# A conditioned transformer block with self-attention, cross-attention and an MLP

A Trainium2 kernel in raw Bass, and a series of changes to it. Each change is traced through the code, then its result is given.

The kernel pipelines 16 batch items over a loop of `t`, in which each engine runs sections A and B of 16 slots; `run` calls `slot(s)` and then the tasks that the engine's plan places at that slot. In each slot the tensor engine issues two scan matmuls, which the vector engine reduces to maxima, and two score matmuls, whose result the scalar engine exponentiates. Most other products rotate through `bank`: `counts` numbers each use in tensor-engine order, `take` waits until the previous user of that bank is emptied, and `full` makes a reader wait for `s_full` to pass the use's number. The weighted sums go through `pv_bank`, guarded by `s_pv` and `s_pt`. Named semaphores order all engines and the loads and stores of the sync engine.

## The inputs

The reference program's inputs, by name, type and shape:

~~~text
x: float32 [16, 256, 256]
cond_1024: float32 [16, 256]
ctx_1024: float32 [16, 256, 256]
L0_xcond_W_mod: float32 [256, 1536]
L0_xcond_b_mod: float32 [1536]
L0_xcond_W_qkv: float32 [256, 768]
L0_xcond_b_qkv: float32 [768]
L0_xcond_W_proj: float32 [256, 256]
L0_xcond_b_proj: float32 [256]
L0_xcond_W_qc: float32 [256, 256]
L0_xcond_b_qc: float32 [256]
L0_xcond_W_kvc: float32 [256, 512]
L0_xcond_b_kvc: float32 [512]
L0_xcond_W_cproj: float32 [256, 256]
L0_xcond_b_cproj: float32 [256]
L0_xcond_W_mlp1: float32 [256, 1024]
L0_xcond_b_mlp1: float32 [1024]
L0_xcond_W_mlp2: float32 [1024, 256]
L0_xcond_b_mlp2: float32 [256]
~~~

## The kernel

This version passes the check below. Parts that the changes do not touch are left out, as marked.

~~~python
import concourse.bass as bass
from concourse import mybir
from contextlib import ExitStack
fp32 = mybir.dt.float32
f32r = mybir.dt.float32r
ALU = mybir.AluOpType
ACT = mybir.ActivationFunctionType
AXIS = mybir.AxisListType
B, N, H, NH, MLP = 16, 256, 256, 16, 1024
HD = H // NH
CB = H // 128
NB = N // 128
FB = MLP // 128
PAIRS = NH // 2
EPS = 1e-6
SCALE = HD ** -0.5
HI, LO = 0, 1
NSCAN, NPV, NBANK = 2, 1, 3
FIRST, LAST = -1, B + 2
SP_PLAN = {
    "A": [("gate_a", 0, 1), ("gate_m", -3, 4), ("max_y1", -2, 8), ("x_in", 2, 9), ("k_x", 1, 10), ("q_y0", -1, 12),
          ("max_x0", 0, 13), ("q_x", 1, 15), ("q_y1", -1, 15)],
    "B": [("max_x1", 0, 0), ("c_in", 1, 1), ("max_y0", -1, 4), ("k_y", 0, 4), ("out", -3, 4)],
}
PE_PLAN = {
    "A": [("up0a", -3, 0), ("up0b", -3, 1), ("pv_x3", -1, 1), ("max_y1", -2, 1),
          ("v_xa", 0, 2), ("v_xb", 0, 2), ("T_x", 1, 3), ("up2a", -3, 3), ("up2b", -3, 4), ("out_xa", -1, 5),
          ("out_xb", -1, 5), ("k_xa", 1, 7), ("k_xb", 1, 7), ("pv_y0", -2, 7),
          ("T_y", -1, 8), ("max_x0", 0, 9), ("pv_y1", -2, 9), ("q_ya", -1, 9), ("q_yb", -1, 9), ("q_xa", 1, 12),
          ("q_xb", 1, 13), ("pv_y2", -2, 14)],
    "B": [("pv_y3", -2, 0), ("max_x1", 0, 0), ("v_ya", -1, 1), ("v_yb", -1, 1), ("down0a", -3, 1), ("down0b", -3, 3),
          ("T_c", 0, 3), ("out_ya", -2, 5), ("out_yb", -2, 5), ("pv_x0", 0, 5), ("k_ya", 0, 7), ("k_yb", 0, 7),
          ("max_y0", -1, 8), ("pv_x1", 0, 8), ("T_m", -2, 10), ("down1a", -3, 12), ("down1b", -3, 14),
          ("pv_x2", 0, 14)],
}
ACT_PLAN = {
    "A": [("up0", -3, 0), ("up1", -3, 0), ("max_y1", -2, 2), ("v_x", 0, 2), ("T_x", 1, 3), ("up2", -3, 5),
          ("k_x", 1, 6), ("up3", -3, 7), ("T_y", -1, 7), ("q_y", -1, 9), ("max_x0", 0, 9), ("q_x", 1, 13)],
    "B": [("max_x1", 0, 0), ("v_y", -1, 2), ("T_c", 0, 3), ("k_y", 0, 7), ("max_y0", -1, 8), ("T_m", -2, 12)],
}
DVE_PLAN = {
    "A": [("pt_x1", -1, 0), ("pn_x1", -1, 1), ("po_x1", -1, 3), ("stats_c", 0, 4), ("out_x", -1, 5),
          ("stats_y", -1, 5), ("norm_y", -1, 7), ("k_x", 1, 7), ("T_y", -1, 8), ("pt_y0", -2, 8), ("q_y", -1, 10),
          ("pn_y0", -2, 15), ("q_x", 1, 15), ("po_y0", -2, 15)],
    "B": [("pt_y1", -2, 1), ("pn_y1", -2, 1), ("po_y1", -2, 3), ("down0", -3, 3), ("T_c", 0, 4), ("out_y", -2, 5),
          ("stats_m", -2, 5), ("k_y", 0, 8), ("pt_x0", 0, 10), ("pn_x0", 0, 12), ("down1", -3, 13),
          ("stats_x", 2, 15), ("po_x0", 0, 15)],
}
POOL_PLAN = {
    "A": [("gate", -1, 0), ("norm_x", 1, 3), ("T_x", 1, 4), ("x2_bias", -3, 4), ("x_bias", 0, 5), ("root_y", -1, 15)],
    "B": [("norm_c", 0, 0), ("sum0", -3, 6), ("norm_m", -2, 6), ("T_m", -2, 10), ("sum1", -3, 11),
          ("x1_bias", -1, 13)],
}
BANKED = {"up0", "up1", "up2", "up3", "max_x0", "max_x1", "max_y0", "max_y1", "out_x", "out_y", "T_c", "T_y", "T_x",
          "T_m", "k_x", "q_x", "k_y", "q_y", "v_x", "v_y", "down0", "down1"}
DUET = {"up0": ("up0", "up1"), "up2": ("up2", "up3")}
HALVED = BANKED - {"T_c", "T_y", "T_x", "T_m", "max_x0", "max_x1", "max_y0", "max_y1"}
def within(b):
    return 0 <= b < B
def counts():
    use, scans, scores, groups, n = {}, {}, {}, {}, [0, 0, 0, 0]
    filled = []
    for t in range(FIRST, LAST + 1):
        for letter, scan, attend in (("A", ("x", t), ("y", t - 2)), ("B", ("y", t - 1), ("x", t))):
            if within(scan[1]):
                scans[scan] = n[1]
                n[1] += NH
            if within(attend[1]):
                scores[attend] = n[2]
                n[2] += NH
            for name, shift, _ in PE_PLAN[letter]:
                if not within(t + shift):
                    continue
                stage = name[:-1] if name[:-1] in HALVED else name
                for stage in DUET.get(stage, (stage,)):
                    if stage in BANKED and name[-1] != "b":
                        use[stage, t + shift] = n[0]
                        n[0] += 1
                    if stage in BANKED and name[-1] != "a":
                        filled.append(use[stage, t + shift])
                if name[:2] == "pv":
                    assert n[3] == scores[name[3], t + shift] // 4 + int(name[4])
                    groups[name, t + shift] = n[3]
                    n[3] += 1
    assert filled == list(range(n[0]))
    return use, scans, scores, groups
USE, SCANS, SCORES, GROUPS = counts()
USER = {n: stage for stage, n in USE.items()}
def build(nc, x, ctx_in, cond, bias, rows_in, bv_rows, wm1, wm2, wqk, wvx, wqc, wkvc, wo, wup, wdown, out):
    def head_of(half, g, j):
        return (2 * (2 * half + g) + j // 2) + PAIRS * (j % 2)
    def wait(eng, sem, value):
        if value > 0:
            eng.wait_ge(sem, value)
    es = ExitStack()
    with es:
        def sb(name, shape, dt=fp32):
            return es.enter_context(nc.sbuf_tensor(name, shape, dt))
        def sem(name):
            return es.enter_context(nc.semaphore(name))
        def dram(name, shape, dt=fp32):
            return nc.dram_tensor(name, shape, dt, kind="Internal").ap()
        W = sb("W", [128, 2, 5120], f32r)
        def weight(start, blocks, cols):
            return [W[:, part, start:start + blocks * cols].rearrange("p (c n) -> p c n", c=blocks)
                    for part in (HI, LO)]
        w_qk = weight(0, CB, 2 * H)
        w_v = weight(1024, CB, H)
        w_qc = weight(1536, CB, H)
        w_kvc = weight(2048, CB, 2 * H)
        w_up = weight(3072, CB, MLP)
        w_down = sb("w_down", [128, FB, H])
        w_out = {s: sb(f"w_out_{s}", [128, 2, H]) for s in "xy"}
        w_gated = sb("w_gated", [128, 2, H])
        QS = {"x": [sb(f"QS_x{i}", [128, PAIRS, N], f32r) for i in range(2)],
              "y": [sb("QS_y", [128, PAIRS, N], f32r)] * 2}
        KS = {s: [sb(f"KS_{s}{i}", [128, PAIRS, N], f32r) for i in range(2)] for s in "xy"}
        SQ = {s: sb(f"SQ_{s}", [128, 2, 2, N], f32r) for s in "xy"}
        SK = sb("SK", [128, 2, 2, N], f32r)
        V = {s: sb(f"V_{s}", [128, NB, NH, 32]) for s in "xy"}
        P = sb("P", [128, 8, NB, N])
        xT = {k: sb(f"xT_{k}", [128, 2, CB, N], f32r) for k in "xyc"}
        xT["m"] = xT["y"]
        xn = {k: sb(f"xn_{k}", [128, NB, H]) for k in "xy"}
        xn["c"], xn["m"] = xn["x"], xn["y"]
        xm = sb("xm", [128, CB, N])
        HH = sb("HH", [128, FB, N])
        x_in = [sb(f"x_in{i}", [128, NB, H]) for i in range(2)]
# ... lines 129 to 135 left out
        PT = sb("PT", [128, 2, 8, 32])
        PN = sb("PN", [128, 8, 2, HD])
        OT = sb("OT", [128, 2, N])
        rsum = sb("rsum", [128, 2, 8])
        MX = {s: sb(f"MX_{s}", [128, 2, NB, 2, PAIRS // 2], f32r) for s in "xy"}
        MT = [sb(f"MT{i}", [PAIRS, N], f32r) for i in range(2)]
# ... lines 142 to 150 left out
        gate_a = sb("gate_a", [128, 2, H])
        gate_m = sb("gate_m", [128, 2, H])
        silu = sb("silu", [128, 4, CB * B])
        mod_all = sb("mod_all", [128, B, 8])
        bv = sb("bv", [128, 2, 2, B])
        flat_P = P[:, :, :, :].rearrange("p a b c -> p (a b c)")
        raw_m1 = flat_P[:, 0:1024].rearrange("p (c n) -> p c n", c=CB)
        raw_m2 = flat_P[:, 1024:3072].rearrange("p (c n) -> p c n", c=CB)
        raw_qk = flat_P[:, 3072:4096]
        flat_V = V["y"][:, :, :, :].rearrange("p a h d -> p (a h d)")
        raw_v, raw_qc, raw_kvc = flat_V[:, 0:512], flat_V[:, 512:1024], flat_P[:, 0:1024]
        raw_up = HH[:, :, :].rearrange("p a b -> p (a b)")
        rows = HH[0:B, 0:5, :]
        d_gate = dram("d_gate", (B, 4 * H))
        d_c = dram("d_c", (1, H))
        scan_bank = [es.enter_context(nc.psum_tensor(f"scan{i}", [128, 512], fp32)) for i in range(NSCAN)]
        score_bank = [es.enter_context(nc.psum_tensor(f"score{i}", [128, 512], fp32)) for i in range(2)]
        pv_bank = [es.enter_context(nc.psum_tensor(f"pv{i}", [128, 512], fp32)) for i in range(NPV)]
        bank = [es.enter_context(nc.psum_tensor(f"bank{i}", [128, 512], fp32)) for i in range(NBANK)]
        s_ident = sem("s_ident")
        s_ones = sem("s_ones")
        s_cond = sem("s_cond")
        s_bias = sem("s_bias")
        s_rows = sem("s_rows")
        s_wm = [sem(f"s_wm{i}") for i in range(2)]
        s_raw = [sem(f"s_raw{i}") for i in range(5)]
        s_wout = sem("s_wout")
        s_wdown = sem("s_wdown")
        s_whi = sem("s_whi")
        s_wlo = sem("s_wlo")
        s_exp0 = sem("s_exp0")
        s_silu = sem("s_silu")
        s_mod = sem("s_mod")
        s_modC = sem("s_modC")
        s_rowsC = sem("s_rowsC")
        s_gateD = sem("s_gateD")
        s_bc = sem("s_bc")
        s_x, s_c = [sem(f"s_x_in{i}") for i in range(2)], sem("s_c")
        s_gate_a, s_gate_m = sem("s_gate_a"), sem("s_gate_m")
        s_out = sem("s_out")
        s_load = {k: sem(f"s_load_{k}") for k in ("q_x", "k_x", "q_y0", "q_y1", "k_y")}
        s_row = {s: [sem(f"s_row_{s}{i}") for i in range(2)] for s in "xy"}
        s_full = sem("s_full")
        s_hi = {k: sem(f"s_hi_{k}") for k in ("T_y", "T_c", "q_x", "k_x", "q_y", "k_y")}
        s_lo = {k: sem(f"s_lo_{k}") for k in ("q_x", "k_x", "q_y", "k_y")}
        s_xm = {k: sem(f"s_xm_{k}") for k in "xm"}
        s_xT_hi = {k: sem(f"s_xT_hi_{k}") for k in "xm"}
        s_xT = {k: sem(f"s_xT_{k}") for k in "xycm"}
        s_V = {s: sem(f"s_V_{s}") for s in "xy"}
        s_MT = {s: [sem(f"s_MT_{s}{i}") for i in range(2)] for s in "xy"}
        s_HH = sem("s_HH")
        s_duet = sem("s_duet")
        s_scan_full, s_scan_done = sem("s_scan_full"), sem("s_scan_done")
        s_score_full, s_exp = sem("s_score_full"), sem("s_exp")
        s_pv, s_pt, s_rc, s_pn, s_OT = sem("s_pv"), sem("s_pt"), sem("s_rc"), sem("s_pn"), sem("s_OT")
        s_stats = {k: sem(f"s_stats_{k}") for k in "xycm"}
        s_mv = {k: sem(f"s_mv_{k}") for k in "xycm"}
        s_ve = {k: sem(f"s_ve_{k}") for k in "xycm"}
        s_rstd = {k: sem(f"s_rstd_{k}") for k in "xycm"}
        s_xn = {k: sem(f"s_xn_{k}") for k in "xycm"}
        s_x_bias, s_x1, s_x1_bias, s_x2, s_x2_bias = (sem(n) for n in ("s_x_bias", "s_x1", "s_x1_bias", "s_x2",
                                                                      "s_x2_bias"))
        s_gated = sem("s_gated")
        s_y = [sem(f"s_y{a}") for a in range(NB)]
        s_sum = [sem(f"s_sum{a}") for a in range(NB)]
        block = es.enter_context(nc.Block())
        MODC, QXC, KXC, QYC, KYC, MLPC = 0, 12, 14, 16, 18, 20
        PARTS = ((HI, HI), (HI, LO), (LO, HI))
        RAW = ((raw_qk, 0), (raw_v, 1024), (raw_qc, 1536), (raw_kvc, 2048), (raw_up, 3072))
        LOADS = 6 * 16
        def full(eng, name, b):
            n = USE[name, b]
            eng.wait_ge(s_full, n + 1)
            return bank[n % NBANK]
        def emptied(name, b):
            kind, s = name[:2], name[2:]
            if kind == "up":
                return s_HH, FB // 2 * b + int(s) + 1
            if kind == "ma":
                return s_MT[name[4]][int(name[5])], b + 1
            if kind == "do":
                return s_y[int(name[4])], b + 1
            return {"T_x": s_xm["x"], "T_m": s_xm["m"], "T_y": s_xT["y"], "T_c": s_xT["c"], "v_x": s_V["x"],
                    "v_y": s_V["y"], "out_x": s_x1, "out_y": s_x2, **s_lo}[name], b + 1
        def run(plan, letter, t, slot, tasks):
            for s in range(NH):
                slot(s)
                for name, shift, at in plan[letter]:
                    if at == s and within(t + shift):
                        tasks[name](t + shift)
        def half_index(s, b, half):
            return GROUPS[f"pv_{s}{2 * half}", b] // 2
        @block.sync
        def _(sp):
# ... lines 245 to 248 left out
            sp.dma_start(raw_m2, wm2).then_inc(s_wm[1], 16)
            sp.dma_start(rows, rows_in).then_inc(s_rows, 16)
            for i, s in enumerate("xy"):
                sp.dma_start(w_out[s][:, :, :], wo[i]).then_inc(s_wout, 16)
# ... lines 253 to 283 left out
            def maxima(s, half, b):
                sp.wait_ge(s_MT[s][half], b + 1)
                sp.dma_start(QS[s][b % 2][3 * HD:3 * HD + 65:64, 4 * half:4 * half + 4, :].bitcast(fp32),
                             MT[half][:, :].bitcast(fp32)).then_inc(s_row[s][half], 16)
            def load_gate_a(b):
                if b > 0:
                    sp.wait_ge(s_gated, b)
                    sp.wait_ge(s_x_bias, b)
                sp.dma_start(gate_a[:, :, :], d_gate[b:b + 1, 0:2 * H].rearrange("a (k n) -> a k n", k=2)
                             .to_broadcast([128, 2, H])).then_inc(s_gate_a, 16)
            def load_gate_m(b):
                if b > 0:
                    sp.wait_ge(s_y[1], b)
                    sp.wait_ge(s_x2_bias, b)
                sp.dma_start(gate_m[:, :, :], d_gate[b:b + 1, 2 * H:4 * H].rearrange("a (k n) -> a k n", k=2)
                             .to_broadcast([128, 2, H])).then_inc(s_gate_m, 16)
            def load_x(b):
                if b == 0:
                    return
                if b >= 2:
                    sp.wait_ge(s_x_bias, b - 1)
                    sp.wait_ge(s_xn["x"], b - 1)
                sp.dma_start(x_in[b % 2][:, :, :], x[b].rearrange("(a p) c -> p a c", p=128)).then_inc(s_x[b % 2], 16)
            def load_c(b):
                if b == 0:
                    return
                sp.wait_ge(s_xn["c"], b)
                sp.dma_start(c_in[:, :, :], ctx_in[b].rearrange("(a p) c -> p a c", p=128)).then_inc(s_c, 16)
            def store(b):
                for a in range(NB):
                    sp.wait_ge(s_sum[a], b + 1)
                sp.dma_start(out[b].rearrange("(a p) c -> p a c", p=128), y[:, :, :]).then_inc(s_out, 16)
# ... lines 316 to 324 left out
            for t in range(FIRST, LAST + 1):
                if t == 0:
                    sp.dma_start(w_down[:, :, :], wdown).then_inc(s_wdown, 16)
                    sp.wait_ge(s_rowsC, 2)
                    sp.dma_start(d_gate.rearrange("b (k n) -> b k n", k=4), rows[:, 0:4, :]).then_inc(s_gateD, 16)
                    sp.dma_start(d_c.rearrange("a (k n) -> a k n", k=1), rows[0:1, 4:5, :]).then_inc(s_gateD, 16)
                    sp.wait_ge(s_gateD, 32)
                    sp.dma_start(raw_up, wup).then_inc(s_raw[4], 16)
# ... lines 333 to 338 left out
        def _(pool):
# ... lines 340 to 346 left out
            def root(k, b):
                pool.wait_ge(s_mv[k], b + 1)
                nc.gpsimd.tensor_tensor(var_eps[k][:, :], mv[k][:, :, 1], eps[:, :], ALU.add).then_inc(s_ve[k], 1)
                pool.wait_ge(s_ve[k], b + 1)
                nc.gpsimd.tensor_tensor(rstd[k][:, :], var_eps[k][:, :], minus_half[:, :],
                                        ALU.pow).then_inc(s_rstd[k], 1)
# ... lines 353 to 365 left out
            def split(k, b):
# ... lines 367 to 369 left out
                else:
                    pool.wait_ge(s_lo["q_y"], min(b + 2, B))
                nc.gpsimd.tensor_copy(xT[k][:, HI, :, :], xm[:, :, :]).then_inc(s_xT_hi[k], 1)
                pool.wait_ge(s_xT_hi[k], b + 1)
                nc.gpsimd.tensor_tensor(xT[k][:, LO, :, :], xm[:, :, :], xT[k][:, HI, :, :].bitcast(fp32),
                                        ALU.subtract).then_inc(s_xT[k], 1)
            def gate(b):
                if b == 0:
                    pool.wait_ge(s_wout, 16 * 3)
                pool.wait_ge(s_gate_a, 16 * (b + 1))
                wait(pool, s_x1, b)
                nc.gpsimd.tensor_tensor(w_gated[:, :, :], w_out["x"][:, :, :],
                                        gate_a[:, 0:1, :].to_broadcast([128, 2, H]), ALU.mult).then_inc(s_gated, 1)
            def biased_x(b):
                pool.wait_ge(s_gate_a, 16 * (b + 1))
                pool.wait_ge(s_x[b % 2], 16 * (b // 2 + 1))
                wait(pool, s_x1, b)
                nc.gpsimd.tensor_tensor(x_bias[:, :, :], x_in[b % 2][:, :, :],
                                        gate_a[:, 1:2, :].to_broadcast([128, NB, H]), ALU.add).then_inc(s_x_bias, 1)
            def biased_x1(b):
                if b == 0:
                    pool.wait_ge(s_bc, 16)
                pool.wait_ge(s_x1, b + 1)
                wait(pool, s_x2, b)
                nc.gpsimd.tensor_tensor(x1_bias[:, :, :], x1[:, :, :],
                                        bc_c[:, :].unsqueeze(1).to_broadcast([128, NB, H]),
                                        ALU.add).then_inc(s_x1_bias, 1)
            def biased_x2(b):
                pool.wait_ge(s_gate_m, 16 * (b + 1))
                pool.wait_ge(s_x2, b + 1)
                for a in range(NB):
                    wait(pool, s_sum[a], b)
                nc.gpsimd.tensor_tensor(x2_bias[:, :, :], x2[:, :, :],
                                        gate_m[:, 1:2, :].to_broadcast([128, NB, H]), ALU.add).then_inc(s_x2_bias, 1)
            def total(a, b):
                pool.wait_ge(s_y[a], b + 1)
                pool.wait_ge(s_x2_bias, b + 1)
                nc.gpsimd.tensor_tensor(y[:, a, :], y[:, a, :], x2_bias[:, a, :], ALU.add).then_inc(s_sum[a], 1)
# ... lines 408 to 417 left out
            for t in range(FIRST, LAST + 1):
                run(POOL_PLAN, "A", t, lambda s: None, tasks)
                run(POOL_PLAN, "B", t, lambda s: None, tasks)
                if t == -1:
# ... lines 422 to 427 left out
                    last.then_inc(s_ones, 1)
        @block.tensor
        def _(pe):
            def modulation(part, to, blocks, raw):
                for k, blk in enumerate(blocks):
                    for c in range(CB):
                        last = nc.tensor.matmul(to[:, k * B:(k + 1) * B], raw[:, c, blk * 128:(blk + 1) * 128],
                                                silu[:, 3, c * B:(c + 1) * B], start=(c == 0), stop=(c == CB - 1))
                last.then_inc(s_mod, 1)
            def gates():
                pe.wait_ge(s_modC, 1)
                for i, c0 in enumerate((0, 3 * H)):
                    for c in range(CB):
                        nc.tensor.matmul(score_bank[0][0:B, i * H:(i + 1) * H], silu[:, 3, c * B:(c + 1) * B],
                                         raw_m2[:, c, c0:c0 + H], start=(c == 0), stop=(c == CB - 1))
                pe.wait_ge(s_wout, 16 * 3)
                for i, s in enumerate("xy"):
                    for half in range(2):
                        last = nc.tensor.matmul(pv_bank[0][0:B, i * H:(i + 1) * H], bv[:, i, half, :],
                                                w_out[s][:, half, :], start=(half == 0), stop=(half == 1))
                last.then_inc(s_mod, 1)
            def take(name, b):
                n = USE[name, b]
                if n >= NBANK:
                    pe.wait_ge(*emptied(*USER[n - NBANK]))
                return bank[n % NBANK]
            def transposes(name, k, b):
                pe.wait_ge(s_xn[k], b + 1)
                to = take(name, b)
                for c in range(CB):
                    for a in range(NB):
                        last = nc.tensor.transpose(to[:, c * N + a * 128:c * N + (a + 1) * 128],
                                                   xn[k][:, a, c * 128:(c + 1) * 128], ident[:, :])
                last.then_inc(s_full, 1)
            def halves(name, f):
                def first(b):
                    f(b, 0, take(name, b))
                def second(b):
                    f(b, 1, bank[USE[name, b] % NBANK]).then_inc(s_full, 1)
                return {name + "a": first, name + "b": second}
            def columns(w, k, blk, b, i, to):
                pe.wait_ge(s_xT[k], b + 1)
                n = 0
                for c in range(CB):
                    for p, q in PARTS:
                        last = nc.tensor.matmul(to[:, i * N:(i + 1) * N],
                                                w[p][:, c, (blk + i) * 128:(blk + i + 1) * 128],
                                                xT[k][:, q, c, :], start=(n == 0), stop=(n == 3 * CB - 1))
                        n += 1
                return last
            def duet(name, w, k, blk):
                first, second = DUET[name]
                def rows(to, start, lo, b, opens):
                    n = 0
                    for i in range(2):
                        for c in range(CB):
                            for p, q in PARTS:
                                col = (start + i) * 128
                                yield nc.tensor.matmul(to[:, i * N:(i + 1) * N], w[p][lo:lo + 64, c, col:col + 128],
                                                       xT[k][lo:lo + 64, q, c, :], start=opens and n == 0,
                                                       stop=not opens and n % (3 * CB) == 3 * CB - 1,
                                                       skip_group_check=True)
                                n += 1
                def begin(b):
                    pe.wait_ge(s_xT[k], b + 1)
                    to = [take(first, b), take(second, b)]
                    for last in zip(rows(to[0], blk, 0, b, True), rows(to[1], blk + 2, 64, b, True)):
                        pass
                    last[1].then_inc(s_duet, 1)
                def end(b):
                    to = [bank[USE[first, b] % NBANK], bank[USE[second, b] % NBANK]]
                    pe.wait_ge(s_duet, 2 * b + (2 if name == "up2" else 1))
                    for last in zip(rows(to[0], blk, 64, b, False), rows(to[1], blk + 2, 0, b, False)):
                        pass
                    last[0].then_inc(s_full, 1)
                    last[1].then_inc(s_full, 1)
                return {name + "a": begin, name + "b": end}
            def values(w, c0, k, b, a, to):
                n = 0
                for c in range(CB):
                    for p, q in PARTS:
                        last = nc.tensor.matmul(to[:, a * H:(a + 1) * H], xT[k][:, p, c, a * 128:(a + 1) * 128],
                                                w[q][:, c, c0:c0 + H], start=(n == 0), stop=(n == 3 * CB - 1))
                        n += 1
                return last
            def maxima(s, half, b):
                pe.wait_ge(s_scan_done, SCANS[s, b] + PAIRS * (half + 1))
                to = take(f"max_{s}{half}", b)
                for a in range(NB):
                    last = nc.tensor.transpose(to[0:PAIRS, a * 128:(a + 1) * 128],
                                               MX[s][:, half, a, :, :].rearrange("p b c -> p (b c)").bitcast(fp32),
                                               ident[:, :])
                last.then_inc(s_full, 1)
            def outputs(s, b, a, to):
                if s == "x":
                    pe.wait_ge(s_gated, b + 1)
                pe.wait_ge(s_OT, half_index(s, b, 1) + 1)
                w = w_gated if s == "x" else w_out["y"]
                for half in range(2):
                    last = nc.tensor.matmul(to[:, a * H:(a + 1) * H], OT[:, half, a * 128:(a + 1) * 128],
                                            w[:, half, :], start=(half == 0), stop=(half == 1))
                return last
            def down(a, b, part, to):
                if b == 0:
                    pe.wait_ge(s_wdown, 16)
                pe.wait_ge(s_HH, FB // 2 * (b + 1))
                for c in range(part * FB // 2, (part + 1) * FB // 2):
                    last = nc.tensor.matmul(to[:, 0:H], HH[:, c, a * 128:(a + 1) * 128], w_down[:, c, :],
                                            start=(c == 0), stop=(c == FB - 1))
                return last
            def weighted(s, grp, b):
                half, g = divmod(grp, 2)
                pe.wait_ge(s_exp, SCORES[s, b] + 4 * grp + 4)
                if grp == 0:
                    pe.wait_ge(s_V[s], b + 1)
                if g == 0:
                    wait(pe, s_pt, half_index(s, b, half) - NPV + 1)
                for kb in range(NB):
                    for j in range(4):
                        last = nc.tensor.matmul(
                            pv_bank[half % NPV][32 * j:32 * j + 32, g * N:(g + 1) * N],
                            V[s][:, kb, head_of(half, g, j), :],
                            P[:, (4 * grp + j) % 8, kb, :], start=(kb == 0), stop=(kb == NB - 1))
                last.then_inc(s_pv, 1)
            tasks = {
                **{f"pv_{s}{g}": lambda b, s=s, g=g: weighted(s, g, b) for s in "xy" for g in range(4)},
                **{f"max_{s}{h}": lambda b, s=s, h=h: maxima(s, h, b) for s in "xy" for h in range(2)},
                **{f"T_{k}": lambda b, k=k: transposes(f"T_{k}", k, b) for k in "xycm"},
                **duet("up0", w_up, "m", 0),
                **duet("up2", w_up, "m", 4),
                **halves("q_x", lambda b, i, to: columns(w_qk, "x", 0, b, i, to)),
                **halves("k_x", lambda b, i, to: columns(w_qk, "x", 2, b, i, to)),
                **halves("q_y", lambda b, i, to: columns(w_qc, "y", 0, b, i, to)),
                **halves("k_y", lambda b, i, to: columns(w_kvc, "c", 0, b, i, to)),
                **halves("v_x", lambda b, i, to: values(w_v, 0, "x", b, i, to)),
                **halves("v_y", lambda b, i, to: values(w_kvc, H, "c", b, i, to)),
                **halves("out_x", lambda b, i, to: outputs("x", b, i, to)),
                **halves("out_y", lambda b, i, to: outputs("y", b, i, to)),
                **halves("down0", lambda b, i, to: down(0, b, i, to)),
                **halves("down1", lambda b, i, to: down(1, b, i, to)),
            }
            def section(letter, t, s1, b1, s2, b2):
                scans, scores = SCANS.get((s1, b1)), SCORES.get((s2, b2))
                def slot(s):
                    p, par = divmod(s, 2)
                    if scans is not None and s == 0:
                        pe.wait_ge(s_load["k_" + s1], LOADS * (b1 + 1))
                    if scans is not None and s1 == "x" and s == 0:
                        pe.wait_ge(s_load["q_x"], LOADS * (b1 + 1))
                    if scans is not None and s1 == "y" and s % PAIRS == 0:
                        pe.wait_ge(s_load[f"q_y{s // PAIRS}"], LOADS * (b1 + 1))
                    if scores is not None and s % PAIRS == 0:
                        pe.wait_ge(s_row[s2][s // PAIRS], 16 * (b2 + 1))
                    for i in range(NB):
                        if scans is not None:
                            n, row = scans + s, 64 * (1 - par)
                            if i == 0:
                                wait(pe, s_scan_done, n - NSCAN + 1)
                            scanned = nc.tensor.matmul(
                                scan_bank[n % NSCAN][:, i * N:(i + 1) * N],
                                QS[s1][b1 % 2][row:row + 3 * HD, p, i * 128:(i + 1) * 128],
                                KS[s1][b1 % 2][row:row + 3 * HD, p, :], start=True, stop=True)
                            if i == NB - 1:
                                scanned.then_inc(s_scan_full, 1)
                        if scores is not None:
                            row = 64 * par
                            if i == 0:
                                wait(pe, s_exp, scores + s - 1)
                            scored = nc.tensor.matmul(
                                score_bank[s % 2][:, i * N:(i + 1) * N],
                                KS[s2][b2 % 2][row:row + 3 * HD + 1, p, i * 128:(i + 1) * 128],
                                QS[s2][b2 % 2][row:row + 3 * HD + 1, p, :], start=True, stop=True)
                            if i == NB - 1:
                                scored.then_inc(s_score_full, 1)
                run(PE_PLAN, letter, t, slot, tasks)
            pe.wait_ge(s_ident, 1)
            pe.wait_ge(s_wm[0], 16)
            pe.wait_ge(s_silu, 4)
            modulation(0, score_bank[0], (0, 1, 2, 3), raw_m1)
            for t in range(FIRST, LAST + 1):
                if t == -1:
                    pe.wait_ge(s_wlo, 1)
                if t == 0:
                    pe.wait_ge(s_wlo, 4)
                if t == 3:
                    pe.wait_ge(s_wlo, 5)
                section("A", t, "x", t, "y", t - 2)
                if t == 0:
                    pe.wait_ge(s_rowsC, 1)
                section("B", t, "y", t - 1, "x", t)
                if t == -1:
                    pe.wait_ge(s_wm[1], 16)
                    modulation(1, score_bank[1], (2, 3, 4, 5), raw_m2)
                    gates()
        @block.scalar
        def _(act):
# ... lines 624 to 627 left out
            def split_weight(i):
                src, start = RAW[i]
                act.wait_ge(s_raw[i], 16)
                dst = W[:, HI, start:start + src.shape[1]]
                nc.scalar.activation(dst, src, ACT.Copy).then_inc(s_whi, 1)
            def copied(name, k, b):
                if k == "y":
                    wait(act, s_HH, FB // 2 * (b - 1))
                else:
                    wait(act, s_V["y"], b)
                src = full(act, name, b)
                nc.scalar.activation(xT[k][:, HI, :, :].rearrange("p c n -> p (c n)"), src[:, :],
                                     ACT.Copy).then_inc(s_hi[name], 1)
            def modulated(name, k, col, b):
                if k == "x":
                    wait(act, s_xT["m"], b - 3)
                else:
                    act.wait_ge(s_xT["x"], min(b + 4, B))
                src = full(act, name, b)
                for c in range(CB):
# ... lines 648 to 650 left out
                last.then_inc(s_xm[k], 1)
            def projected(name, dst, col, b):
                if name == "k_x":
                    wait(act, s_load["k_y"], LOADS * (b - 1))
# ... lines 655 to 666 left out
            def up(u, b):
                src = full(act, f"up{u}", b)
                for i in range(2):
                    col = MLPC + 2 * u + i
                    last = nc.scalar.activation(HH[:, 2 * u + i, :], src[:, i * N:(i + 1) * N],
                                                ACT.Gelu_apprx_tanh, bias=bias_cols[:, col:col + 1])
                last.then_inc(s_HH, 1)
            def values(s, b):
                if b == 0:
                    act.wait_ge(s_ones, 4 if s == "x" else 5)
                if b > 0:
                    act.wait_ge(s_pv, GROUPS[f"pv_{s}3", b - 1] + 1)
                src = full(act, f"v_{s}", b)
                nc.scalar.activation(V[s][:, :, :, 0:HD],
                                     src[:, :].rearrange("p (a h d) -> p a h d", a=NB, d=HD), ACT.Copy)\
                    .then_inc(s_V[s], 1)
            def maxima(s, half, b):
                if s == "x":
                    wait(act, s_row["y"][half], 16 * (b - 1))
                else:
                    act.wait_ge(s_row["x"][half], 16 * min(b + 2, B))
                src = full(act, f"max_{s}{half}", b)
                nc.scalar.activation(MT[half][:, :], src[0:PAIRS, 0:N], ACT.Copy).then_inc(s_MT[s][half], 1)
# ... lines 690 to 733 left out
        def _(dve):
# ... lines 735 to 751 left out
            def norm_y(b):
                dve.wait_ge(s_rstd["y"], b + 1)
                wait(dve, s_xm["m"], b - 1)
                for a in range(NB):
                    last = nc.vector.tensor_scalar(xn["y"][:, a, :], x1[:, a, :], mv["y"][:, a, 0:1],
                                                   rstd["y"][:, a:a + 1], ALU.subtract, ALU.mult)
                last.then_inc(s_xn["y"], 1)
            def split_copied(name, k, b):
                src = full(dve, name, b)
                dve.wait_ge(s_hi[name], b + 1)
                nc.vector.tensor_tensor(xT[k][:, LO, :, :].rearrange("p c n -> p (c n)"), src[:, :],
                                        xT[k][:, HI, :, :].rearrange("p c n -> p (c n)").bitcast(fp32),
                                        ALU.subtract).then_inc(s_xT[k], 1)
            def projected(name, dst, col, b):
                src = full(dve, name, b)
                dve.wait_ge(s_hi[name], b + 1)
                for i in range(2):
                    last = nc.vector.scalar_tensor_tensor(
                        out=dst[:, LO, i, :], in0=src[:, i * N:(i + 1) * N], scalar=bias_cols[:, col + i:col + i + 1],
                        in1=dst[:, HI, i, :].bitcast(fp32), op0=ALU.add, op1=ALU.subtract)
                last.then_inc(s_lo[name], 1)
            def turned(s, half, b):
                m = half_index(s, b, half)
                dve.wait_ge(s_pv, 2 * m + 2)
                nc.vector.transpose(PT[:, :, :, :].rearrange("p a b c -> p (a b c)"), pv_bank[half % NPV][:, :])\
                    .then_inc(s_pt, 1)
# ... lines 778 to 785 left out
            def returned(s, half, b):
                m = half_index(s, b, half)
                if s == "x" and b >= 2:
                    dve.wait_ge(s_full, USE["out_y", b - 2] + 1)
                if s == "y" and b + 1 < B:
                    dve.wait_ge(s_full, USE["out_x", b + 1] + 1)
                dve.wait_ge(s_pn, m + 1)
                nc.vector.transpose(OT[:, half, :], PN[:, :, :, :].rearrange("p a b c -> p (a b c)"))\
                    .then_inc(s_OT, 1)
            def out_x(b):
                dve.wait_ge(s_x_bias, b + 1)
                wait(dve, s_x1_bias, b)
                wait(dve, s_xn["y"], b)
                src = full(dve, "out_x", b)
                nc.vector.tensor_tensor(x1[:, :, :].rearrange("p a c -> p (a c)"), src[:, :],
                                        x_bias[:, :, :].rearrange("p a c -> p (a c)"), ALU.add).then_inc(s_x1, 1)
            def out_y(b):
                dve.wait_ge(s_x1_bias, b + 1)
                wait(dve, s_x2_bias, b)
                wait(dve, s_xn["m"], b)
                src = full(dve, "out_y", b)
                nc.vector.tensor_tensor(x2[:, :, :].rearrange("p a c -> p (a c)"), src[:, :],
                                        x1_bias[:, :, :].rearrange("p a c -> p (a c)"), ALU.add).then_inc(s_x2, 1)
            def down(a, b):
                if a == 0:
                    wait(dve, s_out, 16 * b)
                    dve.wait_ge(s_gate_m, 16 * (b + 1))
                src = full(dve, f"down{a}", b)
                nc.vector.tensor_tensor(y[:, a, :], src[:, 0:H], gate_m[:, 0, :], ALU.mult).then_inc(s_y[a], 1)
# ... lines 815 to 833 left out
            def section(letter, t, s1, b1):
                scans = SCANS.get((s1, b1))
                def slot(s):
# ... lines 837 to 842 left out
                    nc.vector.tensor_reduce(MX[s1][:, half, :, par, p],
                                            scan_bank[n % NSCAN][:, :].rearrange("p (a n) -> p a n", a=NB),
                                            AXIS.X, ALU.max, negate=True).then_inc(s_scan_done, 1)
                run(DVE_PLAN, letter, t, slot, tasks)
            def split_weight(i):
                src, start = RAW[i]
                cols = slice(start, start + src.shape[1])
                dve.wait_ge(s_whi, i + 1)
                nc.vector.tensor_tensor(W[:, LO, cols], src,
                                        W[:, HI, cols].bitcast(fp32), ALU.subtract).then_inc(s_wlo, 1)
            def modulation(part, src):
                dve.wait_ge(s_mod, part + 1)
                for k in range(4):
                    blk = 6 * part + k
                    last = nc.vector.tensor_scalar(mod_all[:, :, 4 * part + k], src[:, k * B:(k + 1) * B],
                                                   bias_cols[:, blk:blk + 1], float(k // 2), ALU.add, ALU.add)
                last.then_inc(s_modC, 1)
            def gates():
# ... lines 861 to 868 left out
                nc.vector.tensor_tensor(rows[:, 1, :], rows[:, 1, :], rows[:, 0, :], ALU.mult)
                nc.vector.tensor_tensor(rows[:, 3, :], rows[:, 3, :], rows[:, 2, :], ALU.mult).then_inc(s_rowsC, 1)
            dve.wait_ge(s_exp0, 1)
            nc.vector.tensor_scalar_add(silu[:, 2, :], silu[:, 1, :], 1.0).then_inc(s_silu, 1)
# ... lines 873 to 891 left out
def kernel(**inputs):
# ... lines 893 to 895 left out
    def of(name):
        return np.asarray(inputs["L0_xcond_" + name], dtype=np.float32)
    def folded(w):
        return w.reshape(-1, 128, w.shape[-1]).transpose(1, 0, 2)
    def by_channel(w):
        return w.reshape(*w.shape[:-1], 2, PAIRS, HD).swapaxes(-1, -2).reshape(w.shape)
    def by_half(w):
        return w.reshape(*w.shape[:-1], 2, 2, PAIRS // 2, HD).swapaxes(-1, -2).reshape(w.shape)
    def by_tile(rows):
        out = np.zeros((128, 2, rows.shape[-1]), np.float32)
        for half in range(2):
            for g in range(2):
                for j in range(4):
                    head = (2 * (2 * half + g) + j // 2) + PAIRS * (j % 2)
                    out[32 * j + HD * g:32 * j + HD * (g + 1), half] = rows[head * HD:(head + 1) * HD]
        return out
# ... lines 912 to 936 left out
    for name, a in laid.items():
        a = np.ascontiguousarray(a, dtype=np.float32)
        arrays["in_" + name] = a
        args.append(nc.dram_tensor("in_" + name, a.shape, mybir.dt.from_np(a.dtype), kind="ExternalInput").ap())
    args.append(nc.dram_tensor("out_x", (B, N, H), fp32, kind="ExternalOutput").ap())
# ... lines 942 to 945 left out
~~~

## The check

Each version is built for the chip and then run in the instruction-level simulator with its race detector on. The run must end, and the outputs must be finite and agree with the reference within bounds. A version can fail by a data race (a PSUM bank conflict among them), a semaphore race, a deadlock, NaN or inf, wrong values, a read of memory that it has not written, or a refusal by the build. The simulator fills memory that was never written with NaN and refuses most reads of bytes that still belong to an earlier tile.

## Change 1, to the kernel above

~~~diff
--- before.py
+++ after.py
@@ -15,7 +15,7 @@
 EPS = 1e-6
 SCALE = HD ** -0.5
 HI, LO = 0, 1
-NSCAN, NPV, NBANK = 2, 1, 3
+NSCAN, NPV, NBANK = 2, 2, 2
 FIRST, LAST = -1, B + 2
 SP_PLAN = {
     "A": [("gate_a", 0, 1), ("gate_m", -3, 4), ("max_y1", -2, 8), ("x_in", 2, 9), ("k_x", 1, 10), ("q_y0", -1, 12),
@@ -23,9 +23,9 @@
     "B": [("max_x1", 0, 0), ("c_in", 1, 1), ("max_y0", -1, 4), ("k_y", 0, 4), ("out", -3, 4)],
 }
 PE_PLAN = {
-    "A": [("up0a", -3, 0), ("up0b", -3, 1), ("pv_x3", -1, 1), ("max_y1", -2, 1),
-          ("v_xa", 0, 2), ("v_xb", 0, 2), ("T_x", 1, 3), ("up2a", -3, 3), ("up2b", -3, 4), ("out_xa", -1, 5),
-          ("out_xb", -1, 5), ("k_xa", 1, 7), ("k_xb", 1, 7), ("pv_y0", -2, 7),
+    "A": [("up0a", -3, 0), ("up1a", -3, 0), ("up0b", -3, 0), ("up1b", -3, 0), ("pv_x3", -1, 1), ("max_y1", -2, 1),
+          ("v_xa", 0, 2), ("v_xb", 0, 2), ("T_x", 1, 3), ("up2a", -3, 3), ("up2b", -3, 5), ("out_xa", -1, 5),
+          ("out_xb", -1, 5), ("k_xa", 1, 7), ("k_xb", 1, 7), ("up3a", -3, 7), ("up3b", -3, 7), ("pv_y0", -2, 7),
           ("T_y", -1, 8), ("max_x0", 0, 9), ("pv_y1", -2, 9), ("q_ya", -1, 9), ("q_yb", -1, 9), ("q_xa", 1, 12),
           ("q_xb", 1, 13), ("pv_y2", -2, 14)],
     "B": [("pv_y3", -2, 0), ("max_x1", 0, 0), ("v_ya", -1, 1), ("v_yb", -1, 1), ("down0a", -3, 1), ("down0b", -3, 3),
@@ -53,7 +53,6 @@
 }
 BANKED = {"up0", "up1", "up2", "up3", "max_x0", "max_x1", "max_y0", "max_y1", "out_x", "out_y", "T_c", "T_y", "T_x",
           "T_m", "k_x", "q_x", "k_y", "q_y", "v_x", "v_y", "down0", "down1"}
-DUET = {"up0": ("up0", "up1"), "up2": ("up2", "up3")}
 HALVED = BANKED - {"T_c", "T_y", "T_x", "T_m", "max_x0", "max_x1", "max_y0", "max_y1"}
 def within(b):
     return 0 <= b < B
@@ -72,12 +71,11 @@
                 if not within(t + shift):
                     continue
                 stage = name[:-1] if name[:-1] in HALVED else name
-                for stage in DUET.get(stage, (stage,)):
-                    if stage in BANKED and name[-1] != "b":
-                        use[stage, t + shift] = n[0]
-                        n[0] += 1
-                    if stage in BANKED and name[-1] != "a":
-                        filled.append(use[stage, t + shift])
+                if stage in BANKED and name[-1] != "b":
+                    use[stage, t + shift] = n[0]
+                    n[0] += 1
+                if stage in BANKED and name[-1] != "a":
+                    filled.append(use[stage, t + shift])
                 if name[:2] == "pv":
                     assert n[3] == scores[name[3], t + shift] // 4 + int(name[4])
                     groups[name, t + shift] = n[3]
@@ -199,7 +197,6 @@
         s_V = {s: sem(f"s_V_{s}") for s in "xy"}
         s_MT = {s: [sem(f"s_MT_{s}{i}") for i in range(2)] for s in "xy"}
         s_HH = sem("s_HH")
-        s_duet = sem("s_duet")
         s_scan_full, s_scan_done = sem("s_scan_full"), sem("s_scan_done")
         s_score_full, s_exp = sem("s_score_full"), sem("s_exp")
         s_pv, s_pt, s_rc, s_pn, s_OT = sem("s_pv"), sem("s_pt"), sem("s_rc"), sem("s_pn"), sem("s_OT")
@@ -475,33 +472,6 @@
                                                 xT[k][:, q, c, :], start=(n == 0), stop=(n == 3 * CB - 1))
                         n += 1
                 return last
-            def duet(name, w, k, blk):
-                first, second = DUET[name]
-                def rows(to, start, lo, b, opens):
-                    n = 0
-                    for i in range(2):
-                        for c in range(CB):
-                            for p, q in PARTS:
-                                col = (start + i) * 128
-                                yield nc.tensor.matmul(to[:, i * N:(i + 1) * N], w[p][lo:lo + 64, c, col:col + 128],
-                                                       xT[k][lo:lo + 64, q, c, :], start=opens and n == 0,
-                                                       stop=not opens and n % (3 * CB) == 3 * CB - 1,
-                                                       skip_group_check=True)
-                                n += 1
-                def begin(b):
-                    pe.wait_ge(s_xT[k], b + 1)
-                    to = [take(first, b), take(second, b)]
-                    for last in zip(rows(to[0], blk, 0, b, True), rows(to[1], blk + 2, 64, b, True)):
-                        pass
-                    last[1].then_inc(s_duet, 1)
-                def end(b):
-                    to = [bank[USE[first, b] % NBANK], bank[USE[second, b] % NBANK]]
-                    pe.wait_ge(s_duet, 2 * b + (2 if name == "up2" else 1))
-                    for last in zip(rows(to[0], blk, 64, b, False), rows(to[1], blk + 2, 0, b, False)):
-                        pass
-                    last[0].then_inc(s_full, 1)
-                    last[1].then_inc(s_full, 1)
-                return {name + "a": begin, name + "b": end}
             def values(w, c0, k, b, a, to):
                 n = 0
                 for c in range(CB):
@@ -553,8 +523,10 @@
                 **{f"pv_{s}{g}": lambda b, s=s, g=g: weighted(s, g, b) for s in "xy" for g in range(4)},
                 **{f"max_{s}{h}": lambda b, s=s, h=h: maxima(s, h, b) for s in "xy" for h in range(2)},
                 **{f"T_{k}": lambda b, k=k: transposes(f"T_{k}", k, b) for k in "xycm"},
-                **duet("up0", w_up, "m", 0),
-                **duet("up2", w_up, "m", 4),
+                **halves("up0", lambda b, i, to: columns(w_up, "m", 0, b, i, to)),
+                **halves("up1", lambda b, i, to: columns(w_up, "m", 2, b, i, to)),
+                **halves("up2", lambda b, i, to: columns(w_up, "m", 4, b, i, to)),
+                **halves("up3", lambda b, i, to: columns(w_up, "m", 6, b, i, to)),
                 **halves("q_x", lambda b, i, to: columns(w_qk, "x", 0, b, i, to)),
                 **halves("k_x", lambda b, i, to: columns(w_qk, "x", 2, b, i, to)),
                 **halves("q_y", lambda b, i, to: columns(w_qc, "y", 0, b, i, to)),
~~~

The change splits the paired `up` matmuls into four separate `halves` tasks, drops `DUET`, reschedules them in `PE_PLAN`, and sets two `pv_bank` and two `bank` buffers. Two things are to be checked: whether every `take` waits on a use that `ACT_PLAN` and `DVE_PLAN` empty without first needing the new one, and whether `weighted` and `turned` pick the same `pv_bank` under the `s_pt` wait.

`counts` now numbers a full iteration `up0, up1, max_y1, v_x, T_x, up2, out_x, k_x, up3, T_y, max_x0, q_y, q_x, max_x1, v_y, down0, T_c, out_y, k_y, max_y0, T_m, down1`. With `NBANK` 2 a `take` waits for the use two before. `k_xa` waits for `up2`, at slot 5 of `ACT_PLAN`, ahead of `k_x` at 6. `up3a` waits for `out_x`, at vector slot 5, and `max_x0` for `up3`, at scalar slot 7. Only `q_y` stands ahead of an earlier use, `max_x0`, and it is filled before `q_xa`, which waits for `max_x0`. No wait therefore needs the new use, and shorter first and last iterations keep this order.

Four groups make a score block, so half-index `m` satisfies `m % 2 == half`, and both functions take `pv_bank[half % NPV]`. `weighted` waits for `s_pt` at `m - 1`, which covers half `m - 2`, that bank's previous reader. `turned` waits for `s_pv` at `2 * m + 2`, both groups. Two scan, two score, two `pv` and two `bank` tensors use exactly eight PSUM banks.

Verdict: it passes the check.

Result: the version passed the check.

## Change 2, on top of change 1

~~~diff
--- before.py
+++ after.py
@@ -15,7 +15,7 @@
 EPS = 1e-6
 SCALE = HD ** -0.5
 HI, LO = 0, 1
-NSCAN, NPV, NBANK = 2, 2, 2
+NSCAN, NPV, NBANK = 2, 1, 3
 FIRST, LAST = -1, B + 2
 SP_PLAN = {
     "A": [("gate_a", 0, 1), ("gate_m", -3, 4), ("max_y1", -2, 8), ("x_in", 2, 9), ("k_x", 1, 10), ("q_y0", -1, 12),
~~~

The change sets `NPV` to one and `NBANK` to three, leaving the four separate `up` tasks and all plans as they are. Two things are to be checked: whether the `s_pt` wait in `weighted` keeps the single `pv_bank` from being overwritten before `turned` reads it and can always be met, and whether `take`, `full` and `emptied` agree on each `bank` with three in rotation.

With `NPV` 1 every half uses `pv_bank[0]`, and the wait before a half's first group becomes `s_pt` at `m`: all earlier halves have been read by `turned`. Each such wait looks back. `pv_y0` (A, slot 7) needs `pt_x1`, which needs `pv_x3` from slot 1. `pv_y2` (A 14) needs `pt_y0`, which needs `pv_y1` from slot 9. `pv_x0` (B 5) needs `pt_y1` and so `pv_y3` from slot 0; `pv_x2` (B 14) needs `pt_x0` and so `pv_x1` from slot 8. The tensor engine has issued the needed groups before it waits.

`take` returns `bank[n % NBANK]` after the emptying of `USER[n - NBANK]`, use `n - 3`, the same bank; `full` and the second task of `halves` index by the same number. Adjacent `up0` and `up1`, open together, have different banks. `assert filled == list(range(n[0]))` keeps `s_full` in number order. In the reader plans a stage follows only stages filled at most one use later (`q_y` before `max_x0`), so a wait three uses back can always be met. The PSUM tensors total 2 + 2 + 1 + 3 = 8.

Verdict: it passes the check.

Result: the version passed the check.

## Change 3, to the kernel above

~~~diff
--- before.py
+++ after.py
@@ -15,7 +15,7 @@
 EPS = 1e-6
 SCALE = HD ** -0.5
 HI, LO = 0, 1
-NSCAN, NPV, NBANK = 2, 1, 3
+NSCAN, NPV, NBANK = 2, 2, 2
 FIRST, LAST = -1, B + 2
 SP_PLAN = {
     "A": [("gate_a", 0, 1), ("gate_m", -3, 4), ("max_y1", -2, 8), ("x_in", 2, 9), ("k_x", 1, 10), ("q_y0", -1, 12),
~~~

The change sets `NPV` to two and `NBANK` to two, keeping the `duet` tasks and all plans. Two things are to be checked: whether the use that `take` waits for before `k_xa` is emptied by a task that `ACT_PLAN` does not place behind `k_x`, and whether `weighted` and `turned` alternate over `pv_bank` in step with the `s_pt` wait.

Iterations -1 to 2 hold 3, 8, 13 and 16 uses, so `t = 3`, the first with `up` stages, numbers `up0` 40, `up1` 41, `max_y1` 42, `v_x` 43, `T_x` 44, `up2` 45, `up3` 46, `out_x` 47, `k_x` 48. With `NBANK` 2, `k_xa` waits in `take` for use 46, and `emptied("up3", 0)` is `s_HH` at 4. `ACT_PLAN` has `up2` at slot 5, `k_x` at 6 and `up3` at 7.

After `up2`, `s_HH` is 3 and the scalar engine comes to `k_x`. That task makes the high half of use 48, and a reader gets its bank from `full`, at `s_full` 49. The increment to 49 is that of `k_xb`, behind the wait in `k_xa`. The Trainium skill's PSUM page calls the ScalarE queue strict FIFO, so `up3` cannot pass `k_x`. The tensor engine waits for `up3`, and `up3` waits for the tensor engine.

The `pv` banks do agree: `m % 2 == half`, and `s_pt` at `m - 1` covers half `m - 2`. The rotation of `bank` alone stops the kernel.

Verdict: it deadlocks.

Result: the version deadlocked.

~~~text
DeadlockException: Deadlock detected!
simulate(): machine quiescent with 11 timeline(s) still parked — deadlock:
  Core 0: PE waits for ACT, ACT waits for PE.
  Core 0: PE is stuck at I-3253 (EventSemaphore, just before kernel.py:473): s_HH (Sem163) is 3 and must be >= 4. ACT I-11154 (Activation, kernel.py:671) would add 1, but comes 5 instructions after I-11148, where ACT is stuck; 60 more instructions would add to it.
  Core 0: ACT is stuck at I-11148 (Activation, kernel.py:664): s_full (Sem138) is 48 and must be >= 49. PE I-3266 (Matmult, kernel.py:473) would add 1, but comes 12 instructions after I-3253, where PE is stuck; 303 more instructions would add to it.
[cut]
~~~

## Change 4, to the kernel above

~~~diff
--- before.py
+++ after.py
@@ -553,8 +553,10 @@
                 **{f"pv_{s}{g}": lambda b, s=s, g=g: weighted(s, g, b) for s in "xy" for g in range(4)},
                 **{f"max_{s}{h}": lambda b, s=s, h=h: maxima(s, h, b) for s in "xy" for h in range(2)},
                 **{f"T_{k}": lambda b, k=k: transposes(f"T_{k}", k, b) for k in "xycm"},
-                **duet("up0", w_up, "m", 0),
-                **duet("up2", w_up, "m", 4),
+                **halves("up0", lambda b, i, to: columns(w_up, "m", 0, b, i, to)),
+                **halves("up1", lambda b, i, to: columns(w_up, "m", 2, b, i, to)),
+                **halves("up2", lambda b, i, to: columns(w_up, "m", 4, b, i, to)),
+                **halves("up3", lambda b, i, to: columns(w_up, "m", 6, b, i, to)),
                 **halves("q_x", lambda b, i, to: columns(w_qk, "x", 0, b, i, to)),
                 **halves("k_x", lambda b, i, to: columns(w_qk, "x", 2, b, i, to)),
                 **halves("q_y", lambda b, i, to: columns(w_qc, "y", 0, b, i, to)),
~~~

The change replaces the two `duet` entries in the tensor engine's `tasks` with four `halves` entries for `up0` to `up3`, leaving `PE_PLAN`, `DUET` and `counts` unchanged. Two things are to be checked: whether `PE_PLAN` calls a task that fills each `bank` numbered for `up1` and `up3`, and whether `s_full` rises once per use in the order that `full` expects.

`counts` still expands `up0` and `up2` through `DUET`. At `t = 3`, after 40 uses, it numbers `up0` 40, `up1` 41, `max_y1` 42, `v_x` 43, `T_x` 44, `up2` 45, `up3` 46, `out_x` 47, `k_x` 48, `T_y` 49. `PE_PLAN` names no `up1a` or `up3a`, so uses 41 and 46 are never filled.

`s_full` therefore rises from 40 as follows: `up0b` 41, `max_y1` 42, `v_x` 43, `T_x` 44, `up2b` 45, `out_xb` 46, `k_xb` 47. The vector engine's `out_x`, at slot 5, waits for 48. The next fill is `T_y`, after the tensor engine's slot 8. The scan there is number 80 + 8 = 88 and needs `s_scan_done` at 87. The vector engine has reduced slots 0 to 5, giving 86, and slot 6 lies behind `out_x`. Each engine waits for the other.

A second fault comes earlier but stops nothing: the scalar engine's `up1` is released at 42 by `max_y1` and puts a bank's old contents into `HH`. Only the outputs would show it, and the circle closes first.

Verdict: it deadlocks.

Result: the version deadlocked.

~~~text
DeadlockException: Deadlock detected!
simulate(): machine quiescent with 25 timeline(s) still parked — deadlock:
  core 0 I-12226: parked on SemWait { wait: SyncWait { sync_type: semaphore, id: 138, ant_name: Some("s_full"), wait_mode: sem_ge_imm, wait_value: Some(48), wait_reg: None }, receive_overhead_ns: 7 }
  core 0 I-12228: parked on DeviceAcquire { device: Engine { engine: DVE, component: WAIT_STAGE }, role: OTHER, parts: DeviceParts { mask: 65535, mode: 0 } }
  core 0 I-1249: parked on SemWait { wait: SyncWait { sync_type: semaphore, id: 195, ant_name: Some("s_x1"), wait_mode: sem_ge_imm, wait_value: Some(3), wait_reg: None }, receive_overhead_ns: 35 }
  core 0 I-1251: parked on DeviceAcquire { device: Engine { engine: Pool, component: WAIT_STAGE }, role: OTHER, parts: DeviceParts { mask: 65535, mode: 0 } }
[cut]
~~~
